# A change to a kernel

A Trainium2 kernel in raw Bass. Each change is traced through the code before it is run; then its result is given, and at the end why.

## The inputs

From the reference program:

~~~python
kernel_name = 'mk_xattn_ffn_d1_seqx_r8_2cee23'
~~~

The reference program's inputs, by name, type and shape:

~~~text
x: float32 [128, 64, 128]
ctx_1024: float32 [128, 64, 128]
mask_BxS2_bk0: bool [128, 64]
L0_xattn_Wq: float32 [128, 128]
L0_xattn_bq: float32 [128]
L0_xattn_Wk: float32 [128, 128]
L0_xattn_bk: float32 [128]
L0_xattn_Wv: float32 [128, 128]
L0_xattn_bv: float32 [128]
L0_xattn_Wo: float32 [128, 128]
L0_xattn_bo: float32 [128]
L0_ffn_wg1: float32 [128, 32]
L0_ffn_bg1: float32 [32]
L0_ffn_wg2: float32 [32, 8]
L0_ffn_w_in: float32 [8, 128, 256]
L0_ffn_w_out: float32 [8, 256, 128]
~~~

## The kernel

This version passes the check below. Parts that the changes do not touch are left out, as marked.

~~~python
import math
from contextlib import ExitStack
import numpy as np
import concourse.bass as bass
from concourse import mybir
F32 = mybir.dt.float32
F16 = mybir.dt.float16
U8 = mybir.dt.uint8
U32 = mybir.dt.uint32
ALU = mybir.AluOpType
ACT = mybir.ActivationFunctionType
AX = mybir.AxisListType.X
P = 128
B, L, D = 128, 64, 128
H = 16
DH = D // H
HH = H // 2
E, HID, G = 8, 256, 32
N = B * L
NT = N // P
U = 4
NS = NT // U
SCALE = float(DH) ** -0.5
NEG = 10000000.0
NEG_A, NEG_B = 4000.0, 2500.0
assert NEG_A * NEG_B == NEG
EPS = 1e-5
VM = 64
J = H // 2
KTOP = 2
PARTS = 2
SP_ = NS // PARTS
TP = N // PARTS
BT = 2
BLK = BT * P
REG = TP + BLK
NBP = (KTOP * TP + E * (BLK - 1)) // BLK
NB = PARTS * NBP
RW = D + E
CH = 9
RING = 5
RX = 6
RH = 3
RY = 4
RG = 6
TILES = NT // PARTS
def gathered_by():
    done, out = 0.0, []
    for t in range(NT):
        done = max(done, (t // TILES + 1) * NBP + 3.0) + 2.6 / BT
        out.append(math.ceil(done) + 1)
    return out
GATHERED_BY = gathered_by()
LAST_TABLE = 12
assert LAST_TABLE + RX + 1 < (PARTS - 1) * NBP
def position_encodings():
    half = D // 2
    periods = np.float32(1.0) / np.float32(10000.0) ** (np.arange(half, dtype=np.float32) / np.float32(half))
    angles = np.arange(L, dtype=np.float32)[:, None] * periods[None, :].astype(np.float32)
    return np.stack([np.sin(angles), np.cos(angles)], axis=-1).reshape(L, D).astype(np.float32)
def build(nc, x, ctxT, mask, wqT, bq, wkT, bk, wvT, bv, woT, bo, wg1, bg1, wg2, w_in, w_out, out):
    pe_c = nc.inline_tensor(np.ascontiguousarray(position_encodings().T), name="pe_t")
    ident_c = nc.inline_tensor(np.eye(P, dtype=np.float32), name="ident")
# ... lines 64 to 71 left out
    tri_c = nc.inline_tensor((np.arange(P)[:, None] < np.arange(P)[None, :]).astype(np.float16), name="before")
    region_c = nc.inline_tensor(np.tile(np.arange(PARTS * E, dtype=np.float32) * REG, (P, 1)), name="region")
    blocks_c = nc.inline_tensor(np.tile(np.repeat(np.arange(NBP, dtype=np.float32), E), (P, 1)), name="block_numbers")
    block_rows_c = nc.inline_tensor(
        np.tile(np.repeat(np.arange(NBP, dtype=np.float32) * BLK, E), (P, 1)), name="block_rows")
    up_to_c = nc.inline_tensor(np.tile(np.tril(np.ones((E, E), np.float32)).reshape(-1), (P, 1)), name="experts_up_to")
    experts_c = nc.inline_tensor(np.tile(np.arange(E, dtype=np.float32), (P, 1)), name="expert_numbers")
    pad_c = nc.inline_tensor(np.zeros((BLK, RW), np.float32), name="padding_rows")
    rows_d = nc.dram_tensor("routed_rows", [PARTS * E * REG, RW], F32, kind="Internal").ap()
    y_d = [nc.dram_tensor(f"expert_rows{p}", [NBP * BLK, D], F32, kind="Internal").ap() for p in range(PARTS)]
    x_r = x.rearrange("(t p) d -> p t d", p=P)
    out_r = out.rearrange("(t p) d -> p t d", p=P)
    with ExitStack() as ctx:
        def sb(name, shape, dt=F32):
            return ctx.enter_context(nc.sbuf_tensor(name, shape, dt))
        def sem(name):
            return ctx.enter_context(nc.semaphore(name))
        bank = [ctx.enter_context(nc.psum_tensor(f"bank{i}", [P, 512], F32)) for i in range(8)]
        W0, W1, SA, SB, PTA, PTB, XB, YB = bank
# ... lines 91 to 96 left out
        pe_s, ident = sb("pe_s", [P, L]), sb("ident_s", [P, P])
# ... lines 98 to 115 left out
        var1, shift1 = sb("var1", [P, U]), sb("shift1", [P, U])
        xT = sb("xT", [P, U * P])
        qT = sb("qT", [P, 2, U * P])
        kT = sb("kT", [P, 2, U * P])
        kx = sb("kx", [P, 2, HH, U * P])
        vx = sb("vx", [P, U, J, VM])
        sm = sb("sm", [P, 2, H, L])
        smax = sb("smax", [P, H])
        pt = sb("pt", [P, J, P])
        xo = sb("xo", [P, 4, P])
        rden = sb("rden", [P, J, 2])
        on = sb("on", [P, D])
        onT = sb("onT", [P, P])
        stat2, mv2 = sb("stat2", [P, U, 6]), sb("mv2", [P, U, 2])
        var2, rstd2, shift2 = sb("var2", [P, U]), sb("rstd2", [P, U]), sb("shift2", [P, U])
        rows = sb("rows", [P, 3, U, RW])
        xt2 = sb("xt2", [P, U * P])
        hid_s = sb("hid_s", [G, U * P])
        lg, ex, probs, left = (sb(n, [P, U, E]) for n in ("lg", "ex", "probs", "left"))
# ... lines 135 to 137 left out
        rank = sb("rank", [P, U, E])
        pos_all = sb("pos_all", [P, NT, KTOP])
        pos = sb("pos", [P, 3, KTOP, U], U32)
        (s_st2, s_mv2, s_va2, s_r2, s_xn2, s_rt, s_rte, s_rg, s_rge, s_rl, s_lg, s_lsh, s_rex, s_ch, s_sel, s_rank,
         s_pos, s_gate, s_pch, s_left, s_two) = (sem(n) for n in (
             "ln2_bn", "ln2_stats", "ln2_var_eps", "ln2_rstd", "rows_normed", "xn2_transposed", "xt2_ready",
             "hidden_in_psum", "hidden_ready", "logits_in_psum", "logits_copied", "logits_shifted", "logits_exp",
             "routing_chain", "selection_ready", "rank_in_psum", "positions_ready",
             "gates_written", "positions_chain", "two_largest_replaced", "two_largest_filled"))
        s_scat = [sem(f"rows_scattered{i}") for i in range(2)]
        s_w = sem("weights_in")
        s_x, s_cx, s_m = ([sem(f"{n}{i}") for i in range(RING)] for n in ("x_loaded", "ctx_loaded", "mask_loaded"))
        (s_zero, s_stat, s_xn, s_cp, s_neg, s_xt, s_xTs, s_k, s_kev, s_q, s_qev, s_v, s_vev, s_kz,
         s_sc, s_bqs, s_max, s_sub, s_exp, s_pt, s_ptev, s_pv, s_xev, s_tq, s_rden, s_norm, s_ont,
         s_ontev, s_y, s_xres, s_res, s_bvb, s_cv, s_cvec, s_r1, s_st1, s_cv_ps, s_va1, s_mh) = (sem(n) for n in (
             "zeroed", "ln1_stats", "xn_ready", "ctx_k_ready", "negmask_ready", "xT_in_psum", "xT_ready",
             "k_in_psum", "k2_ready", "q_in_psum", "q2_ready", "v_in_psum", "vx_ready", "kx_zeroed",
             "scores_in_psum", "bq_scaled", "row_max", "scores_shifted", "probs_ready", "pt_in_psum",
             "pt_ready", "pv_in_psum", "xo_ready", "o_in_psum", "rden_ready", "o_normed", "onT_in_psum",
             "onT_ready", "y_in_psum", "x_res_ready", "x1_ready",
             "bv_spread", "cvec_in_psum", "cvec_ready", "ln1_rstd", "ln1_bn", "bias_in_psum",
             "ln1_var_eps", "minus_half_set"))
        s_kx = [sem(f"keys_spread{i}") for i in range(2)]
        KXD = 16 * 2 * HH
        s_w2, s_w3 = sem("attention_constants_in"), sem("routing_constants_in")
        NW, NW2, NW3 = 6, 7, 10
        count = sb("count", [P, E])
        blocks_of, ends = sb("blocks_of", [P, E]), sb("ends", [P, E])
# ... lines 166 to 193 left out
        TBK, UBK, DBK = [SA, SB], [PTA, PTB], [XB, W0]
        def runs(s, lo=0, hi=NS - 1):
            return not isinstance(s, int) or lo <= s <= hi
        with nc.Block() as block:
            @block.sync
            def _(sp):
                def load_ctx(s):
                    sp.dma_start(ctx_in[:, s % RING, :], ctxT[:, s * (U * P):(s + 1) * (U * P)]).then_inc(s_cx[s % RING], 16)
                def load_x(s):
                    sp.dma_start(x_all[:, s * U:(s + 1) * U, :], x_r[:, s * U:(s + 1) * U, :]).then_inc(s_x[s % RING], 16)
                def load_mask(s):
                    for b in range(2):
                        src = mask[s * 2 * U:(s + 1) * 2 * U, :].rearrange("(u b) k -> b u k", b=2)[b]
                        sp.dma_start(mask_in[b * L:(b + 1) * L, s % RING, :, :], src.partition_broadcast(L)
                                     ).then_inc(s_m[s % RING], 16)
                def spread_keys(par):
                    for h in range(H):
                        rows_of_head = slice(h * DH, (h + 1) * DH)
                        sp.dma_start(kx[rows_of_head, par, h % HH, :], kT[rows_of_head, par, :]
                                     ).then_inc(s_kx[par], 16)
# ... lines 214 to 245 left out
                def pad_regions(p):
                    sp.wait_ge(s_tails, p + 1)
                    for e in range(E):
                        first = (p * E + e) * REG
                        at = nc.values_load(tails[0:1, p, e:e + 1], engines=[mybir.EngineType.SP], min_val=first,
                                            max_val=first + TP)
                        sp.dma_start(rows_d[bass.ds(at, BLK), :].rearrange("(p u) w -> p u w", u=BT), pad_s[:, :, :]
                                     ).then_inc(s_tail, 16)
                def body(s, i, par):
                    for u in range(U):
                        if u == 0 and s + 4 < NS:
                            load_ctx(s + 4)
                            load_x(s + 4)
                            load_mask(s + 4)
                        if u == 1 and s >= SP_ + 2 and (s - 2) % SP_ == 0:
                            pad_regions((s - 2) // SP_ - 1)
                        if u == 3 and s < NS - 2:
                            sp.wait_ge(s_kev, s + 3)
                            sp.wait_ge(s_sc, 8 * s + 8)
                            spread_keys(par)
                for s in range(NS):
# ... lines 267 to 289 left out
                def store_block(b):
                    sp.wait_ge(s_yb, b + 1)
                    sp.dma_start(y_d[b // NBP][b % NBP * BLK:(b % NBP + 1) * BLK, :].rearrange("(p u) d -> p u d", u=BT),
                                 yb[:, b % RY, :, :]).then_inc(s_yst[b % RY], 16)
                def store_tile(t):
                    sp.wait_ge(s_added, t + 1)
                    sp.dma_start(out_r[:, t, :], x_all[:, t, :]).then_inc(s_out, 16)
# ... lines 297 to 307 left out
                for t in range(NT):
                    if GATHERED_BY[t] + 1 >= NB:
                        store_tile(t)
                sp.wait_ge(s_out, 16 * NT)
            @block.tensor
            def _(pe):
                def t_x(s):
                    pe.wait_ge(s_xn, s + 1)
                    for u in range(U):
                        last = nc.tensor.transpose(W0[:, u * P:(u + 1) * P], xn[:, u, :], ident[:, :])
                    last.then_inc(s_xt, 1)
                def project_k(s):
                    pe.wait_ge(s_cp, s + 1)
                    nc.tensor.matmul(W1[:, :], wk_s[:, :], ctx_k[:, :], start=True, stop=True).then_inc(s_k, 1)
                def project_q(s):
                    pe.wait_ge(s_xTs, s + 1)
                    nc.tensor.matmul(W0[:, :], wq_s[:, :], xT[:, :], start=True, stop=True).then_inc(s_q, 1)
                def project_v(s):
                    pe.wait_ge(s_cx[s % RING], 16 * (s // RING + 1))
                    pe.wait_ge(s_qev, s + 1)
                    for u in range(U):
                        last = nc.tensor.matmul(W0[:, u * P:(u + 1) * P], ctx_in[:, s % RING, u * P:(u + 1) * P], wv_s[:, :],
                                                start=True, stop=True)
                    last.then_inc(s_v, 1)
                def scores(t, u, par, i=0, first=False):
                    if u == 0:
                        pe.wait_ge(s_kx[par], KXD * (i + 1))
                    if not first:
                        pe.wait_ge(s_sub, 2 * t)
                    for half in range(2):
                        r = slice(half * 64, half * 64 + 64)
# ... lines 339 to 343 left out
                    for half in range(2):
                        nc.tensor.matmul(S_bank[half][:, :].rearrange("p (h k) -> p h k", k=L), spread_s[:, :],
                                         negmask[:, par, u, :].unsqueeze(1).broadcast_to([P, HH, L]),
                                         start=False, stop=True).then_inc(s_sc, 1)
                def transpose_probs(t, u):
                    pr = sm[:, u % 2, :, :].rearrange("p h k -> p (h k)")
                    for j in range(J):
                        if j % 4 == 0:
                            pe.wait_ge(s_exp, 2 * t + j // 4 + 1)
                        last = nc.tensor.transpose(PT_bank[j // 4][:, (j % 4) * P:(j % 4 + 1) * P],
                                                   pr[:, j * P:(j + 1) * P], ident[:, :])
                        if j % 4 == 3:
                            last.then_inc(s_pt, 1)
                def values(t, u):
                    pe.wait_ge(s_ptev, 2 * t + 2)
                    for j in range(J):
                        o = VM * (j % 2)
                        last = nc.tensor.matmul(XB[o:o + VM, (j // 2) * P:(j // 2 + 1) * P], vx[:, u, j, :],
                                                pt[:, j, :], start=True, stop=True)
                    last.then_inc(s_pv, 1)
                def queries_to_rows(t):
                    pe.wait_ge(s_xev, t + 1)
                    for c in range(4):
                        last = nc.tensor.transpose(YB[:, c * P:(c + 1) * P], xo[:, c, :], ident[:, :])
                    last.then_inc(s_tq, 1)
                def transpose_o(t):
                    pe.wait_ge(s_norm, t + 1)
                    nc.tensor.transpose(YB[:, 0:P], on[:, :], ident[:, :]).then_inc(s_ont, 1)
                def project_o(t):
                    pe.wait_ge(s_ontev, t + 1)
                    nc.tensor.matmul(YB[:, P:2 * P], onT[:, :], wo_s[:, :], start=True, stop=True).then_inc(s_y, 1)
                pe.wait_ge(s_w, 16 * NW)
                project_k(0)
                t_x(0)
                project_q(0)
                pe.wait_ge(s_w2, 16 * NW2)
                pe.wait_ge(s_bvb, 1)
                nc.tensor.matmul(YB[:, 0:D], bvb_s[:, :], wo_s[:, :], start=True, stop=True).then_inc(s_cv_ps, 1)
                pe.wait_ge(s_kev, 1)
                project_k(1)
# ... lines 384 to 390 left out
                def transpose_rows(r, par):
                    pe.wait_ge(s_xn2, r + 1)
                    for u in range(U):
                        last = nc.tensor.transpose(W1[:, u * P:(u + 1) * P], rows[:, par, u, 0:D], ident[:, :])
                    last.then_inc(s_rt, 1)
                def gate_hidden(r):
                    pe.wait_ge(s_rte, r + 1)
                    nc.tensor.matmul(W1[0:G, :], wg1_s[:, :], xt2[:, :], start=True, stop=True).then_inc(s_rg, 1)
                def gate_logits(r):
                    pe.wait_ge(s_rge, r + 1)
                    for u in range(U):
                        last = nc.tensor.matmul(YB[:, 256 + u * E:256 + (u + 1) * E], hid_s[:, u * P:(u + 1) * P],
                                                wg2_s[:, :], start=True, stop=True)
                    last.then_inc(s_rl, 1)
                def rank_tokens(r):
                    pe.wait_ge(s_sel, r + 1)
                    o, n = 288, 288 + U * E
                    nc.tensor.matmul(YB[:, o:n], tri_s[:, :], sel16[:, :, :].rearrange("p u e -> p (u e)"),
                                     start=True, stop=False, skip_group_check=True)
                    for k in range(1, U):
                        nc.tensor.matmul(YB[:, o + k * E:n], ones16[:, :],
                                         sel16[:, 0:U - k, :].rearrange("p u e -> p (u e)"),
                                         start=False, stop=False, skip_group_check=True)
                    for u in range(U):
                        last = nc.tensor.matmul(YB[:, n:n + E], ones16[:, :], sel16[:, u, :],
                                                start=False, stop=(u == U - 1), skip_group_check=True)
                    last.then_inc(s_rank, 1)
                def body(s, i, par):
                    for u in range(U):
                        t = s * U + u
                        before = u or runs(s, 1)
                        transpose_probs(t, u)
                        if before:
                            if u > 1 or runs(s, 1):
                                pe.wait_ge(s_res, t - 1)
                            if u == 2 and runs(s, 2):
                                pe.wait_ge(s_lg, s - 1)
                            if u == 0 and runs(s, 3):
                                pe.wait_ge(s_pch, 6 * s - 16)
                            queries_to_rows(t - 1)
                        if u == 0 and runs(s, 0, NS - 2):
                            pe.wait_ge(s_vev, s + 1)
                            t_x(s + 1)
                        if u == 1 and runs(s, 0, NS - 2):
                            project_q(s + 1)
                        if u == 2 and runs(s, 0, NS - 3):
                            pe.wait_ge(s_kev, s + 2)
                            if runs(s, 2):
                                pe.wait_ge(s_rge, s - 1)
                            project_k(s + 2)
                        if u < 2 or runs(s, 0, NS - 2):
                            if u == 2:
                                pe.wait_ge(s_qev, s + 2)
                                pe.wait_ge(s_neg, s + 2)
                            scores(t + 2, (u + 2) % U, par if u < 2 else 1 - par, i if u < 2 else i + par)
                        if u == 0 and runs(s, 2):
                            if runs(s, 0, NS - 2):
                                pe.wait_ge(s_kev, s + 2)
                            transpose_rows(s - 2, par)
                        if before:
                            transpose_o(t - 1)
                        if u == 3 and runs(s, 0, NS - 2):
                            project_v(s + 1)
                        if u == 0:
                            pe.wait_ge(s_vev, s + 1)
                        values(t, u)
                        if before:
                            pe.wait_ge(s_ontev, t)
                            if u == 1 and runs(s, 2):
                                gate_logits(s - 2)
                            if u == 3 and runs(s, 2):
                                rank_tokens(s - 2)
                            project_o(t - 1)
                        if u == 0 and runs(s, 2):
                            gate_hidden(s - 2)
                for s in range(NS):
                    body(s, s // 2, s % 2)
                pe.wait_ge(s_res, NT - 1)
                pe.wait_ge(s_pos, NS - 2)
                queries_to_rows(NT - 1)
                transpose_rows(NS - 2, 0)
                transpose_o(NT - 1)
                gate_hidden(NS - 2)
                pe.wait_ge(s_ontev, NT)
                project_o(NT - 1)
                def expert_of(b):
                    return nc.values_load(table[0:1, 1, b:b + 1], engines=[mybir.EngineType.PE],
                                          min_val=0, max_val=E - 1)
                def transposes(b):
                    pe.wait_ge(s_xb[b % RX], 16 * (b // RX + 1))
                    if b > 1:
                        pe.wait_ge(s_bte, b - 1)
                    for u in range(BT):
                        last = nc.tensor.transpose(TBK[b % 2][:, u * P:(u + 1) * P], xb[:, b % RX, u, 0:D], ident[:, :])
                    last.then_inc(s_bt, 1)
                def up(b):
                    pe.wait_ge(s_wi[b % RX], 16 * (b // RX + 1))
                    pe.wait_ge(s_bte, b + 1)
                    if b > 1:
                        pe.wait_ge(s_gl, b - 1)
                    for c in range(2):
                        last = nc.tensor.matmul(UBK[b % 2][:, c * BLK:(c + 1) * BLK],
                                                wi[:, b % RX, c * P:(c + 1) * P],
                                                xbT[:, b % RH, :], start=True, stop=True)
                    last.then_inc(s_up, 1)
# ... lines 496 to 509 left out
                def last_gates(b):
                    if b == 0:
                        pe.wait_ge(s_res, NT)
                        gate_logits(NS - 2)
                    if b == 2:
                        pe.wait_ge(s_rge, NS - 1)
                        transpose_rows(NS - 1, 2)
                        pe.wait_ge(s_lg, NS - 1)
                        rank_tokens(NS - 2)
                    if b == 4:
# ... lines 520 to 523 left out
                    if b == 8:
                        pe.wait_ge(s_lg, NS)
                        rank_tokens(NS - 1)
                pe.wait_ge(s_wo, 16)
                pe.wait_ge(s_exp, 2 * NT)
                transposes(0)
                up(0)
# ... lines 531 to 539 left out
            def _(act):
                def k_evac(s, par):
                    act.wait_ge(s_k, s + 1)
                    nc.scalar.activation(kT[:, par, :], W1[:, :], ACT.Identity, bias=bk_s[:, :]).then_inc(s_kev, 1)
                def q_evac(s, par):
                    act.wait_ge(s_q, s + 1)
                    nc.scalar.activation(qT[:, par, :], W0[:, :], ACT.Identity, bias=bq_scaled[:, :],
                                         scale=SCALE).then_inc(s_qev, 1)
                def v_evac(s):
                    act.wait_ge(s_v, s + 1)
                    src = W0[:, :].rearrange("r (uj p c) -> r uj p c", p=2, c=DH)
                    dst = vx[:, :, :, :].rearrange("r u j m -> r (u j) m")
                    for b in range(2):
                        for p in range(2):
                            o = (2 * b + p) * DH
                            last = nc.scalar.activation(dst[p * 64:p * 64 + 64, :, o:o + DH],
                                                        src[b * 64:b * 64 + 64, :, p, :], ACT.Copy)
                    last.then_inc(s_vev, 1)
                def exps(t, u):
                    for half in range(2):
                        act.wait_ge(s_sub, 2 * t + half + 1)
                        heads = sm[:, u % 2, half * HH:(half + 1) * HH, :]
                        nc.scalar.activation(heads, heads, ACT.Exp).then_inc(s_exp, 1)
                def onT_evac(t):
                    act.wait_ge(s_ont, t + 1)
                    nc.scalar.activation(onT[:, :], YB[:, 0:P], ACT.Copy).then_inc(s_ontev, 1)
                for dst, src in ((pe_s[:, :], pe_c.ap()), (wk_s[:, :], wkT), (ident[:, :], ident_c.ap()), (wq_s[:, :], wqT),
                                 (bk_s[:, :], bk.rearrange("(p a) -> p a", a=1)),
                                 (bq_s[:, :], bq.rearrange("(p a) -> p a", a=1))):
                    act.dma_start(dst, src).then_inc(s_w, 16)
                for dst, src in ((spread_s[:, :], spread_c.ap()), (causal[:, :], causal_c.ap()),
                                 (wv_s[:, :], wvT), (ones_s[:, :], ones_c.ap()), (wo_s[:, :], woT)):
                    act.dma_start(dst, src).then_inc(s_w2, 16)
                def ln1_norm(s):
                    act.wait_ge(s_r1, s + 1)
                    for u in range(U):
                        last = nc.scalar.activation(xn[:, u, :], x_all[:, s * U + u, :], ACT.Identity,
                                                    bias=shift1[:, u:u + 1], scale=rstd1[:, u:u + 1])
                    last.then_inc(s_xn, 1)
                def ln2_norm(r, ir, par):
                    if runs(r, 2) and par < 2:
                        act.wait_ge(s_scat[par], 16 * KTOP * U * ir)
                    act.wait_ge(s_r2, r + 1)
                    for u in range(U):
                        last = nc.scalar.activation(rows[:, par, u, 0:D], x_all[:, r * U + u, :], ACT.Identity,
                                                    bias=shift2[:, u:u + 1], scale=rstd2[:, u:u + 1])
                    last.then_inc(s_xn2, 1)
                ln1_norm(0)
                act.wait_ge(s_w, 16 * NW)
                k_evac(0, 0)
                act.wait_ge(s_bqs, 1)
                q_evac(0, 0)
                act.wait_ge(s_xt, 1)
                ln1_norm(1)
                k_evac(1, 1)
                act.wait_ge(s_zero, 2)
                v_evac(0)
                exps(0, 0)
                act.wait_ge(s_w3, 16 * NW3)
                def xt2_evac(r):
                    act.wait_ge(s_rt, r + 1)
                    nc.scalar.activation(xt2[:, :], W1[:, :], ACT.Copy).then_inc(s_rte, 1)
                def gate_gelu(r):
                    act.wait_ge(s_rg, r + 1)
                    if runs(r, 1):
                        act.wait_ge(s_rl, r)
                    nc.scalar.activation(hid_s[:, :], W1[0:G, :], ACT.Gelu, bias=bg1_s[:, :]).then_inc(s_rge, 1)
                def gate_exp(r):
                    act.wait_ge(s_lsh, r + 1)
                    nc.scalar.activation(ex[:, :, :], lg[:, :, :], ACT.Exp).then_inc(s_rex, 1)
                def body(s, i, par):
                    for u in range(U):
                        t = s * U + u
                        for c in range(2):
                            act.wait_ge(s_pt, 2 * t + c + 1)
                            nc.scalar.activation(pt[:, 4 * c:4 * c + 4, :].rearrange("p j q -> p (j q)"),
                                                 PT_bank[c][:, :], ACT.Copy).then_inc(s_ptev, 1)
                        if u < U - 1 or runs(s, 0, NS - 2):
                            exps(t + 1, u + 1)
                        if u == 0 and runs(s, 2):
                            xt2_evac(s - 2)
                        if u == 2 and runs(s, 2):
                            gate_exp(s - 2)
                        if u or runs(s, 1):
                            onT_evac(t - 1)
                        if u == 2 and runs(s, 0, NS - 3):
                            act.wait_ge(s_kx[par], KXD * (i + 1))
                            k_evac(s + 2, par)
                        if u == 1 and runs(s, 0, NS - 2):
                            q_evac(s + 1, 1 - par)
                        act.wait_ge(s_pv, t + 1)
                        nc.scalar.activation(xo[:, :, :].rearrange("p c q -> p (c q)"), XB[:, :], ACT.Copy
                                             ).then_inc(s_xev, 1)
                        if u == 0 and runs(s, 2):
                            gate_gelu(s - 2)
                        if u == 2 and runs(s, 0, NS - 3):
                            act.wait_ge(s_xt, s + 2)
                            ln1_norm(s + 2)
                        if u == 3 and runs(s, 0, NS - 2):
                            v_evac(s + 1)
                        if u == 3 and runs(s, 1):
                            ln2_norm(s - 1, i - 1 + par, 1 - par)
                for s in range(NS):
                    body(s, s // 2, s % 2)
                xt2_evac(NS - 2)
                onT_evac(NT - 1)
                gate_gelu(NS - 2)
                def xbT_evac(b):
                    act.wait_ge(s_bt, b + 1)
                    if b >= RH:
                        act.wait_ge(s_up, b - RH + 1)
                    nc.scalar.activation(xbT[:, b % RH, :], TBK[b % 2][:, 0:BLK], ACT.Copy).then_inc(s_bte, 1)
                def gelus(b):
                    act.wait_ge(s_up, b + 1)
                    if b >= RH:
                        act.wait_ge(s_dn, b - RH + 1)
                    nc.scalar.activation(hb[:, b % RH, :, :].rearrange("p c q -> p (c q)"), UBK[b % 2][:, 0:2 * BLK],
                                         ACT.Gelu).then_inc(s_gl, 1)
                def last_gates(b):
                    if b == 0:
                        gate_exp(NS - 2)
                        ln2_norm(NS - 1, NS // 2 - 1, 2)
                    if b == 2:
                        xt2_evac(NS - 1)
                    if b == 4:
                        gate_gelu(NS - 1)
                    if b == 6:
                        gate_exp(NS - 1)
# ... lines 668 to 677 left out
            def _(dve):
                def ln1_stats(s):
                    dve.wait_ge(s_x[s % RING], 16 * (s // RING + 1))
                    for u in range(U):
                        last = nc.vector.bn_stats(stat1[:, u, :], x_all[:, s * U + u, :])
                    last.then_inc(s_st1, 1)
                def ln1_variance():
                    for u in range(U):
                        last = nc.vector.bn_aggr(mv1[:, u, :], stat1[:, u, :])
                    last.then_inc(s_stat, 1)
                def x_evac(s):
                    dve.wait_ge(s_xt, s + 1)
                    nc.vector.tensor_tensor(xT[:, :].rearrange("p (b k) -> p b k", k=L),
                                            W0[:, :].rearrange("p (b k) -> p b k", k=L),
                                            pe_s[:, :].unsqueeze(1).broadcast_to([P, 2 * U, L]), ALU.add
                                            ).then_inc(s_xTs, 1)
                def make_mask(s, par):
                    dve.wait_ge(s_m[s % RING], 32 * (s // RING + 1))
                    nc.vector.scalar_tensor_tensor(out=negmask[:, par, :, :], in0=mask_in[:, s % RING, :, :], scalar=-NEG_A,
                                                   in1=causal[:, :].unsqueeze(1).broadcast_to([P, U, L]),
                                                   op0=ALU.mult, op1=ALU.min).then_inc(s_neg, 1)
                def row_maxima(t):
                    for half in range(2):
                        dve.wait_ge(s_sc, 2 * t + half + 1)
                        nc.vector.reduce_max(smax[:, half * HH:(half + 1) * HH],
                                             S_bank[half][:, :].rearrange("p (h k) -> p h k", k=L), AX
                                             ).then_inc(s_max, 1)
                def subtract_maxima(t, u):
                    for half in range(2):
                        heads = slice(half * HH, (half + 1) * HH)
                        dve.wait_ge(s_max, 2 * t + half + 1)
                        nc.vector.tensor_tensor(sm[:, u % 2, heads, :],
                                                S_bank[half][:, :].rearrange("p (h k) -> p h k", k=L),
                                                smax[:, heads].unsqueeze(2).broadcast_to([P, HH, L]),
                                                ALU.subtract).then_inc(s_sub, 1)
                def normalise(t):
                    dve.wait_ge(s_tq, t + 1)
                    y = YB[:, :].rearrange("r (j m) -> r j m", m=VM)
                    nc.vector.reciprocal(rden[:, :, :], y[:, :, 4 * DH:4 * DH + 2]).then_inc(s_rden, 1)
                    dve.wait_ge(s_rden, t + 1)
                    for b in range(2):
                        r = slice(b * 64, b * 64 + 64)
                        last = nc.vector.tensor_tensor(
                            on[r, :].rearrange("r (j p c) -> r j p c", p=2, c=DH),
                            y[r, :, 2 * DH * b:2 * DH * (b + 1)].rearrange("r j (p c) -> r j p c", p=2),
                            rden[r, :, :].unsqueeze(3).broadcast_to([64, J, 2, DH]), ALU.mult)
                    last.then_inc(s_norm, 1)
                def residual(t):
                    dve.wait_ge(s_y, t + 1)
                    dve.wait_ge(s_xres, t // U + 1)
                    nc.vector.tensor_tensor(x_all[:, t, :], YB[:, P:2 * P], x_all[:, t, :], ALU.add).then_inc(s_res, 1)
                def ln2_stats(r):
                    dve.wait_ge(s_res, 4 * r + 4)
                    for u in range(U):
                        last = nc.vector.bn_stats(stat2[:, u, :], x_all[:, r * U + u, :])
                    last.then_inc(s_st2, 1)
                def ln2_variance():
                    for u in range(U):
                        last = nc.vector.bn_aggr(mv2[:, u, :], stat2[:, u, :])
                    last.then_inc(s_mv2, 1)
                def wide(v):
                    return v[:, :].unsqueeze(2).broadcast_to([P, U, E])
                def take_logits(r):
                    dve.wait_ge(s_rl, r + 1)
                    if runs(r, 1):
                        dve.wait_ge(s_rex, r)
                    nc.vector.tensor_copy(lg[:, :, :], YB[:, 256:256 + U * E].rearrange("p (u e) -> p u e", e=E)
                                          ).then_inc(s_lg, 1)
                    dve.wait_ge(s_lg, r + 1)
                    nc.vector.reduce_max(r_max[:, :], lg[:, :, :], AX).then_inc(s_ch, 1)
                    dve.wait_ge(s_ch, r * CH + 1)
                    nc.vector.tensor_tensor(lg[:, :, :], lg[:, :, :], wide(r_max), ALU.subtract).then_inc(s_lsh, 1)
                def gate_probs(r):
                    def link(n, ins):
                        ins.then_inc(s_ch, 1)
                        dve.wait_ge(s_ch, r * CH + n)
                    dve.wait_ge(s_rex, r + 1)
                    link(2, nc.vector.reduce_sum(r_sum[:, :], ex[:, :, :], AX))
                    link(3, nc.vector.reciprocal(r_inv[:, :], r_sum[:, :]))
                    link(4, nc.vector.tensor_tensor(probs[:, :, :], ex[:, :, :], wide(r_inv), ALU.mult))
                def find_two_largest(r):
                    for u in range(U):
                        nc.vector.max(largest[:, u, :], probs[:, u, :]).then_inc(s_ch, 1)
                    dve.wait_ge(s_ch, r * CH + 8)
                    nc.vector.tensor_copy(two_largest[:, :, 0:KTOP], largest[:, :, 0:KTOP]).then_inc(s_ch, 1)
                def select(r):
                    for u in range(U):
                        last = nc.vector.match_replace(left[:, u, :], two_largest[:, u, :], probs[:, u, :], -1.0)
                    last.then_inc(s_left, 1)
                    dve.wait_ge(s_left, r + 1)
                    nc.vector.tensor_tensor(sel16[:, :, :], left[:, :, :], probs[:, :, :], ALU.not_equal
                                            ).then_inc(s_sel, 1)
                    dve.wait_ge(s_sel, r + 1)
                def write_gates(r, ir, par):
                    if runs(r, 2) and par < 2:
                        dve.wait_ge(s_scat[par], 16 * KTOP * U * ir)
                    nc.vector.tensor_tensor(rows[:, par, :, D:D + E], sel16[:, :, :], probs[:, :, :], ALU.mult
                                            ).then_inc(s_gate, 1)
                def count_tokens(r):
                    dve.wait_ge(s_rank, r + 1)
                    run = run_s[:, r // SP_, :]
                    nc.vector.tensor_tensor(rank[:, :, :], YB[:, 288:288 + U * E].rearrange("p (u e) -> p u e", e=E),
                                            run.unsqueeze(1).broadcast_to([P, U, E]), ALU.add
                                            ).then_inc(s_pch, 1)
                    dve.wait_ge(s_pch, 6 * r + 1)
                    nc.vector.tensor_tensor(run, YB[:, 288 + U * E:288 + (U + 1) * E], run, ALU.add
                                            ).then_inc(s_pch, 1)
                def positions(r, par):
                    dve.wait_ge(s_pch, 6 * r + 2)
                    nc.vector.tensor_tensor(rank[:, :, :], rank[:, :, :], sel16[:, :, :], ALU.mult).then_inc(s_pch, 1)
                    dve.wait_ge(s_pch, 6 * r + 3)
                    first, second = (pos_all[:, r * U:(r + 1) * U, k] for k in range(KTOP))
                    nc.vector.reduce_max(first, rank[:, :, :], AX).then_inc(s_pch, 1)
                    nc.vector.reduce_sum(second, rank[:, :, :], AX).then_inc(s_pch, 1)
                    dve.wait_ge(s_pch, 6 * r + 5)
                    nc.vector.tensor_tensor(second, second, first, ALU.subtract).then_inc(s_pch, 1)
                    dve.wait_ge(s_pch, 6 * r + 6)
                    nc.vector.tensor_copy(pos[:, par, :, :],
                                          pos_all[:, r * U:(r + 1) * U, :].rearrange("p u k -> p k u")).then_inc(s_pos, 1)
                def over_blocks(v, n=NBP):
                    return v.unsqueeze(1).broadcast_to([P, n, E])
                def over_experts(v, n=NBP):
                    return v.unsqueeze(2).broadcast_to([P, n, E])
                def table_links(n, p):
                    return 15 * p + n
                def count_blocks(p):
                    nc.vector.tensor_copy(tails[:, p, :], run_s[:, p, :]).then_inc(s_tails, 1)
                    nc.vector.tensor_tensor(count[:, :], run_s[:, p, :], region_s[:, p, :], ALU.subtract).then_inc(s_tab, 1)
                    dve.wait_ge(s_tab, table_links(1, p))
                    nc.vector.tensor_tensor(skipped[:, :, :], block_rows[:, :, :], over_blocks(count[:, :]), ALU.is_lt
                                            ).then_inc(s_tab, 1)
                    dve.wait_ge(s_tab, table_links(2, p))
                    nc.vector.reduce_sum(blocks_of[:, :], skipped[:, :, :].rearrange("p b e -> p e b"), AX).then_inc(s_tab, 1)
                    dve.wait_ge(s_tab, table_links(3, p))
                    nc.vector.tensor_tensor(up_to_x[:, :, :], up_to[:, :, :], over_blocks(blocks_of[:, :], E), ALU.mult
                                            ).then_inc(s_tab, 1)
                def experts_of_blocks(p):
                    dve.wait_ge(s_tab, table_links(4, p))
                    nc.vector.reduce_sum(ends[:, :], up_to_x[:, :, :], AX).then_inc(s_tab, 1)
                    dve.wait_ge(s_tab, table_links(5, p))
                    nc.vector.tensor_tensor(past[:, :, :], over_blocks(ends[:, :]), blocks_s[:, :, :], ALU.is_le
                                            ).then_inc(s_tab, 1)
                    dve.wait_ge(s_tab, table_links(6, p))
                    nc.vector.reduce_sum(of_block[:, :], past[:, :, :], AX).then_inc(s_tab, 1)
                    nc.vector.tensor_tensor(skipped[:, :, :], past[:, :, :], over_blocks(blocks_of[:, :]), ALU.mult
                                            ).then_inc(s_tab, 1)
                def rows_of_blocks(p):
                    dve.wait_ge(s_tab, table_links(8, p))
                    nc.vector.reduce_sum(start_of[:, :], skipped[:, :, :], AX).then_inc(s_tab, 1)
                    nc.vector.tensor_scalar(active[:, :], of_block[:, :], float(E), None, ALU.is_lt).then_inc(s_tab, 1)
                    nc.vector.tensor_scalar(row_f[:, :], of_block[:, :], float(REG), None, ALU.mult).then_inc(s_tab, 1)
                    dve.wait_ge(s_tab, table_links(11, p))
                    nc.vector.tensor_tensor(start_of[:, :], blocks_s[:, :, 0], start_of[:, :], ALU.subtract).then_inc(s_tab, 1)
                    nc.vector.tensor_tensor(of_block[:, :], of_block[:, :], active[:, :], ALU.mult).then_inc(s_tab, 1)
# ... lines 832 to 845 left out
                def steps_of_experts(p):
                    nc.vector.tensor_tensor(delta[:, :], ends[:, :], blocks_of[:, :], ALU.subtract).then_inc(s_step, 1)
                    dve.wait_ge(s_step, 4 * p + 1)
                    nc.vector.scalar_tensor_tensor(out=delta[:, :], in0=delta[:, :], scalar=float(BLK),
                                                   in1=region_s[:, p, :], op0=ALU.mult, op1=ALU.subtract).then_inc(s_step, 1)
                    dve.wait_ge(s_step, 4 * p + 2)
                    nc.vector.tensor_tensor(step[:, p, 1:E], delta[:, 1:E], delta[:, 0:E - 1], ALU.subtract
                                            ).then_inc(s_step, 1)
                    nc.vector.tensor_copy(step[:, p, 0:1], delta[:, 0:1]).then_inc(s_step, 1)
# ... lines 855 to 879 left out
                dve.wait_ge(s_w, 16 * NW)
                nc.vector.tensor_scalar(bq_scaled[:, :], bq_s[:, :], SCALE, None, ALU.mult).then_inc(s_bqs, 1)
                x_evac(0)
                dve.wait_ge(s_w2, 16 * NW2)
# ... lines 884 to 895 left out
                dve.wait_ge(s_cv_ps, 1)
                nc.vector.tensor_tensor(cvec[:, :], YB[:, 0:D], bo_s[:, :], ALU.add).then_inc(s_cvec, 1)
                dve.wait_ge(s_w3, 16 * NW3)
                def body(s, i, par):
                    for u in range(U):
# ... lines 901 to 904 left out
                        if after:
                            if u or runs(s, 1):
                                dve.wait_ge(s_pt, 2 * t)
                            row_maxima(t + 1)
                        if u > 1 or runs(s, 1):
# ... lines 910 to 973 left out
                def choose(r, ir, par):
                    take_logits(r)
                    gate_probs(r)
                    find_two_largest(r)
                    dve.wait_ge(s_ch, r * CH + 9)
                    select(r)
                    write_gates(r, ir, par)
                def last_gates(b):
# ... lines 982 to 988 left out
                    if b == 8:
                        count_tokens(NS - 1)
                        positions(NS - 1, 2)
                        dve.wait_ge(s_pch, 6 * NS)
                        count_blocks(PARTS - 1)
                    if b == 9:
# ... lines 995 to 1015 left out
                def gated(b):
                    dve.wait_ge(s_gt, b + 1)
                    if b >= RY:
                        dve.wait_ge(s_yst[b % RY], 16 * (b // RY))
                    dve.wait_ge(s_dn, b + 1)
                    nc.vector.tensor_tensor(yb[:, b % RY, :, :],
                                            DBK[b % 2][:, 0:BT * D].rearrange("p (u d) -> p u d", d=D),
                                            gate[:, b % RH, :].unsqueeze(2).broadcast_to([P, BT, D]), ALU.mult
                                            ).then_inc(s_yb, 1)
                def add_expert_rows(t):
                    g = t % RG
                    dve.wait_ge(s_ga[g], 16 * KTOP * (t // RG + 1))
                    nc.vector.tensor_tensor(x_all[:, t, :], x_all[:, t, :], gathered[:, g, 0, :], ALU.add
                                            ).then_inc(s_pair, 1)
                    dve.wait_ge(s_pair, t + 1)
                    nc.vector.tensor_tensor(x_all[:, t, :], x_all[:, t, :], gathered[:, g, 1, :], ALU.add
                                            ).then_inc(s_added, 1)
# ... lines 1033 to 1044 left out
                def add_positions(s):
                    pool.wait_ge(s_cx[s % RING], 16 * (s // RING + 1))
                    if s:
                        pool.wait_ge(s_k, s)
                    nc.gpsimd.tensor_tensor(ctx_k[:, :].rearrange("p (b k) -> p b k", k=L),
                                            ctx_in[:, s % RING, :].rearrange("p (b k) -> p b k", k=L), pe_s[:, :].unsqueeze(1).broadcast_to([P, 2 * U, L]),
                                            ALU.add).then_inc(s_cp, 1)
                def rstd_1(s):
                    pool.wait_ge(s_stat, s + 1)
                    if runs(s, 1):
                        pool.wait_ge(s_xn, s)
                    nc.gpsimd.tensor_tensor(var1[:, :], mv1[:, :, 1], eps_s[:, :], ALU.add).then_inc(s_va1, 1)
                    nc.gpsimd.tensor_tensor(shift1[:, :], mv1[:, :, 0], minus_one[:, :], ALU.mult).then_inc(s_va1, 1)
                    pool.wait_ge(s_va1, 3 * s + 2)
                    nc.gpsimd.tensor_tensor(rstd1[:, :], var1[:, :], minus_half[:, :], ALU.pow).then_inc(s_va1, 1)
                    pool.wait_ge(s_va1, 3 * s + 3)
                    nc.gpsimd.tensor_tensor(shift1[:, :], shift1[:, :], rstd1[:, :], ALU.mult).then_inc(s_r1, 1)
                def residual_bias(s):
                    pool.wait_ge(s_xn, s + 1)
                    v = x_all[:, s * U:(s + 1) * U, :]
                    nc.gpsimd.tensor_tensor(v, v, cvec[:, :].unsqueeze(1).broadcast_to([P, U, D]), ALU.add
                                            ).then_inc(s_xres, 1)
# ... lines 1067 to 1081 left out
                def rstd_2(r):
                    pool.wait_ge(s_mv2, r + 1)
                    if runs(r, 1):
                        pool.wait_ge(s_xn2, r)
                    nc.gpsimd.tensor_tensor(var2[:, :], mv2[:, :, 1], eps_s[:, :], ALU.add).then_inc(s_va2, 1)
                    nc.gpsimd.tensor_tensor(shift2[:, :], mv2[:, :, 0], minus_one[:, :], ALU.mult).then_inc(s_va2, 1)
                    pool.wait_ge(s_va2, 3 * r + 2)
                    nc.gpsimd.tensor_tensor(rstd2[:, :], var2[:, :], minus_half[:, :], ALU.pow).then_inc(s_va2, 1)
                    pool.wait_ge(s_va2, 3 * r + 3)
                    nc.gpsimd.tensor_tensor(shift2[:, :], shift2[:, :], rstd2[:, :], ALU.mult).then_inc(s_r2, 1)
                def rows_complete(r):
                    pool.wait_ge(s_gate, r + 1)
                    pool.wait_ge(s_xn2, r + 1)
                    pool.wait_ge(s_pos, r + 1)
                def scatter_rows(buf, tiles):
                    for u in tiles:
                        for k in range(KTOP):
                            nc.gpsimd.indirect_dma_start(
                                out=rows_d, out_offset=bass.IndirectOffsetOnAxis(ap=pos[:, buf, k, u:u + 1], axis=0),
                                in_=rows[:, buf, u, :], in_offset=None).then_inc(s_scat[min(buf, 1)], 16)
                def body(s, i, par):
                    for u in range(U):
                        if u == 0:
                            if runs(s, 3):
                                rows_complete(s - 3)
                                scatter_rows(1 - par, (0, 1))
                        if u == 1:
                            if runs(s, 0, NS - 3):
                                rstd_1(s + 2)
                            if runs(s, 3):
                                scatter_rows(1 - par, (2,))
                        if u == 2:
                            if runs(s, 1):
                                rstd_2(s - 1)
                            if runs(s, 3):
                                scatter_rows(1 - par, (3,))
                        if u == 3 and runs(s, 0, NS - 4):
                            add_positions(s + 3)
                        if u == 3 and runs(s, 0, NS - 2):
                            residual_bias(s + 1)
# ... lines 1122 to 1147 left out
def kernel(x, ctx_1024, mask_BxS2_bk0, L0_xattn_Wq, L0_xattn_bq, L0_xattn_Wk, L0_xattn_bk, L0_xattn_Wv, L0_xattn_bv,
# ... lines 1149 to 1151 left out
    def laid(a, *shape):
        a = np.asarray(a)
        return np.ascontiguousarray(a.reshape(shape) if shape else a)
    def turned(a):
        return np.ascontiguousarray(np.asarray(a).T)
# ... lines 1157 to 1168 left out
    ins = [nc.dram_tensor(n, a.shape, mybir.dt.from_np(a.dtype), kind="ExternalInput").ap() for n, a in arrays.items()]
    out = nc.dram_tensor("out", [N, D], F32, kind="ExternalOutput").ap()
# ... lines 1171 to 1174 left out
~~~

## The check

Each version is built for the chip and then run in the instruction-level simulator with its race detector on. The run must end, and the outputs must be finite and agree with the reference within bounds. A version can fail by a data race, a semaphore race, a deadlock, NaN or inf, wrong values, a read of memory that it has not written, or a refusal by the build. The simulator fills memory that was never written with NaN and refuses most reads of bytes that still belong to an earlier tile.

## Change 1, to the kernel above

~~~diff
--- before.py
+++ after.py
@@ -25,7 +25,7 @@
 NEG_A, NEG_B = 4000.0, 2500.0
 assert NEG_A * NEG_B == NEG
 EPS = 1e-5
-VM = 64
+VM = 4 * DH + 2
 J = H // 2
 KTOP = 2
 PARTS = 2
@@ -122,7 +122,6 @@
         sm = sb("sm", [P, 2, H, L])
         smax = sb("smax", [P, H])
         pt = sb("pt", [P, J, P])
-        xo = sb("xo", [P, 4, P])
         rden = sb("rden", [P, J, 2])
         on = sb("on", [P, D])
         onT = sb("onT", [P, P])
@@ -148,12 +147,12 @@
         s_w = sem("weights_in")
         s_x, s_cx, s_m = ([sem(f"{n}{i}") for i in range(RING)] for n in ("x_loaded", "ctx_loaded", "mask_loaded"))
         (s_zero, s_stat, s_xn, s_cp, s_neg, s_xt, s_xTs, s_k, s_kev, s_q, s_qev, s_v, s_vev, s_kz,
-         s_sc, s_bqs, s_max, s_sub, s_exp, s_pt, s_ptev, s_pv, s_xev, s_tq, s_rden, s_norm, s_ont,
+         s_sc, s_bqs, s_max, s_sub, s_exp, s_pt, s_ptev, s_pv, s_rden, s_norm, s_ont,
          s_ontev, s_y, s_xres, s_res, s_bvb, s_cv, s_cvec, s_r1, s_st1, s_cv_ps, s_va1, s_mh) = (sem(n) for n in (
              "zeroed", "ln1_stats", "xn_ready", "ctx_k_ready", "negmask_ready", "xT_in_psum", "xT_ready",
              "k_in_psum", "k2_ready", "q_in_psum", "q2_ready", "v_in_psum", "vx_ready", "kx_zeroed",
              "scores_in_psum", "bq_scaled", "row_max", "scores_shifted", "probs_ready", "pt_in_psum",
-             "pt_ready", "pv_in_psum", "xo_ready", "o_in_psum", "rden_ready", "o_normed", "onT_in_psum",
+             "pt_ready", "pv_in_psum", "rden_ready", "o_normed", "onT_in_psum",
              "onT_ready", "y_in_psum", "x_res_ready", "x1_ready",
              "bv_spread", "cvec_in_psum", "cvec_ready", "ln1_rstd", "ln1_bn", "bias_in_psum",
              "ln1_var_eps", "minus_half_set"))
@@ -355,17 +354,12 @@
                         if j % 4 == 3:
                             last.then_inc(s_pt, 1)
                 def values(t, u):
+                    pe.wait_ge(s_norm, t)
                     pe.wait_ge(s_ptev, 2 * t + 2)
                     for j in range(J):
-                        o = VM * (j % 2)
-                        last = nc.tensor.matmul(XB[o:o + VM, (j // 2) * P:(j // 2 + 1) * P], vx[:, u, j, :],
-                                                pt[:, j, :], start=True, stop=True)
+                        last = nc.tensor.matmul(XB[:, j * VM:(j + 1) * VM], pt[:, j, :], vx[:, u, j, :],
+                                                start=True, stop=True)
                     last.then_inc(s_pv, 1)
-                def queries_to_rows(t):
-                    pe.wait_ge(s_xev, t + 1)
-                    for c in range(4):
-                        last = nc.tensor.transpose(YB[:, c * P:(c + 1) * P], xo[:, c, :], ident[:, :])
-                    last.then_inc(s_tq, 1)
                 def transpose_o(t):
                     pe.wait_ge(s_norm, t + 1)
                     nc.tensor.transpose(YB[:, 0:P], on[:, :], ident[:, :]).then_inc(s_ont, 1)
@@ -420,14 +414,6 @@
                         t = s * U + u
                         before = u or runs(s, 1)
                         transpose_probs(t, u)
-                        if before:
-                            if u > 1 or runs(s, 1):
-                                pe.wait_ge(s_res, t - 1)
-                            if u == 2 and runs(s, 2):
-                                pe.wait_ge(s_lg, s - 1)
-                            if u == 0 and runs(s, 3):
-                                pe.wait_ge(s_pch, 6 * s - 16)
-                            queries_to_rows(t - 1)
                         if u == 0 and runs(s, 0, NS - 2):
                             pe.wait_ge(s_vev, s + 1)
                             t_x(s + 1)
@@ -448,6 +434,12 @@
                                 pe.wait_ge(s_kev, s + 2)
                             transpose_rows(s - 2, par)
                         if before:
+                            if u > 1 or runs(s, 1):
+                                pe.wait_ge(s_res, t - 1)
+                            if u == 2 and runs(s, 2):
+                                pe.wait_ge(s_lg, s - 1)
+                            if u == 0 and runs(s, 3):
+                                pe.wait_ge(s_pch, 6 * s - 16)
                             transpose_o(t - 1)
                         if u == 3 and runs(s, 0, NS - 2):
                             project_v(s + 1)
@@ -467,7 +459,6 @@
                     body(s, s // 2, s % 2)
                 pe.wait_ge(s_res, NT - 1)
                 pe.wait_ge(s_pos, NS - 2)
-                queries_to_rows(NT - 1)
                 transpose_rows(NS - 2, 0)
                 transpose_o(NT - 1)
                 gate_hidden(NS - 2)
@@ -627,9 +618,6 @@
                             k_evac(s + 2, par)
                         if u == 1 and runs(s, 0, NS - 2):
                             q_evac(s + 1, 1 - par)
-                        act.wait_ge(s_pv, t + 1)
-                        nc.scalar.activation(xo[:, :, :].rearrange("p c q -> p (c q)"), XB[:, :], ACT.Copy
-                                             ).then_inc(s_xev, 1)
                         if u == 0 and runs(s, 2):
                             gate_gelu(s - 2)
                         if u == 2 and runs(s, 0, NS - 3):
@@ -711,8 +699,8 @@
                                                 smax[:, heads].unsqueeze(2).broadcast_to([P, HH, L]),
                                                 ALU.subtract).then_inc(s_sub, 1)
                 def normalise(t):
-                    dve.wait_ge(s_tq, t + 1)
-                    y = YB[:, :].rearrange("r (j m) -> r j m", m=VM)
+                    dve.wait_ge(s_pv, t + 1)
+                    y = XB[:, 0:J * VM].rearrange("r (j m) -> r j m", m=VM)
                     nc.vector.reciprocal(rden[:, :, :], y[:, :, 4 * DH:4 * DH + 2]).then_inc(s_rden, 1)
                     dve.wait_ge(s_rden, t + 1)
                     for b in range(2):
~~~

### Trace

1. The diff in order.
 - `VM` goes from 64 to `4 * DH + 2` = 34. This touches the `vx` shape [128, 4, 8, VM] and the view `y`.
 - The buffer `xo` is removed.
 - The semaphores `s_xev` and `s_tq` are removed from both the tuple and the name list.
 - `values` gets `pe.wait_ge(s_norm, t)`. Its output becomes `XB[:, j * VM:(j + 1) * VM]` with `pt` stationary and `vx` moving. `queries_to_rows` is removed.
 - In the PE body, three waits (`s_res`, `s_lg`, `s_pch`) move from before `queries_to_rows(t - 1)` to before `transpose_o(t - 1)`.
 - In the PE tail, the call `queries_to_rows(NT - 1)` is removed.
 - In the ACT body, `act.wait_ge(s_pv, t + 1)` and the XB to xo copy are removed.
 - In `normalise`, the wait becomes `s_pv` and the view `y` reads XB columns 0 to 271.

2. `VM` and the name lists. DH = 128/16 = 8, so VM = 34. In `v_evac`, o = (2b+p)*8 runs 0, 8, 16, 24, and `o:o + DH` ends at 32. Columns 32 and 33 are left for the denominators that `y[:, :, 4 * DH:4 * DH + 2]` reads. The fill of those columns and the zeroes is in left-out lines (behind `s_zero`), so their bounds cannot be checked. Two variables and two strings leave the semaphore lists, at matching places. SBUF use shrinks.

3. The operands of `values`. The Trainium skill (TensorE page) gives `lhsT.T @ rhs`. `pt[:, j, :]` is [2 heads x 64 keys, 128 queries] and `vx[:, u, j, :]` is [2 heads x 64 keys, 34], so the output is [128 queries, 34]. Eight of these fill 272 fp32 columns, 1088 bytes of a 2048-byte bank. The old path placed head pair j at column 64j + m of YB; the new one places it at 34j + m of XB, and `normalise` uses m=VM. Both agree. Each matmul is its own group with `start=True`. A later start clears bits, not data, and none of these matmuls accumulates, so the earlier columns survive.

4. Reuse of XB. Can `values(t)` overwrite XB while `normalise(t-1)` still reads it? `pe.wait_ge(s_norm, t)` asks for t completed normalisations, that is 0 to t-1. At t=0 it is trivial; at t=1 it needs `normalise(0)`, whose `s_pv` of 1 comes from the earlier `values(0)`. At t=63 `transpose_o(62)` has already waited for 63. No cycle appears. In the expert phase XB is `DBK[0]`; `transpose_o(NT - 1)` waits for `s_norm` at NT on the PE queue before any block work, which closes that reuse too.

5. Reuse of `on`. Does `normalise(t)` overwrite `on` while `transpose_o(t-1)` reads it? It waits for `s_pv` at t+1, set by `values(t)`, which the PE issues after `transpose_o(t - 1)` in the same iteration. The skill's TensorE page says matmuls complete in program order, so that read is over.

6. YB and the moved waits. The first YB write in an iteration is now `transpose_o(t - 1)`, and the waits stand directly ahead of it.
 - For t=6 (s=1, u=2) it asks `s_res` for 5, so `residual(4)` has left YB.
 - At s=2, u=2, `s_lg` at 1 covers `take_logits(0)`.
 - At s=3, u=0, `s_pch` at 2 covers both YB reads of `count_tokens(0)`.
 - The ops between the old and new places write W0, W1, SA and SB, not YB.
 The order inside the DVE body is partly left out, so its position of `take_logits` against `residual` is not judged.

7. The tail. `s_res` at NT-1 and `s_pos` at NS-2 still precede `transpose_o(NT - 1)`, and that call waits for `s_norm` at NT by itself. This place closes.

8. The removed ACT block. Its wait `act.wait_ge(s_pv, t + 1)` held every later ACT instruction until `values(t)` had finished. Which later ACT writes relied on it?
 - The `pt` copies of t+1 wait for `s_pt` at 2t+3. `transpose_probs(t + 1)` is issued after `values(t)`, so in-order PE completion covers `pt`.
 - `gate_gelu` waits for `s_rg` and `s_rl`; it writes `hid_s`, which `values` does not read.
 - `ln1_norm(s + 2)` writes `xn` and waits for `s_xt`.
 - `v_evac(s + 1)` at u == 3 writes `vx`, which `values` reads. This one needs a full trace.

9. `vx` across super-steps. `vx` is `[P, U, J, VM]`, with no parity dimension: super-step s+1 overwrites super-step s. Each activation of `v_evac` writes through `"r u j m -> r (u j) m"`, so all four u slots. Take s=0, u=3, t=3.
 - PE order: `transpose_probs(3, 3)`, `scores` for t=5, the waits, `transpose_o(2)`, `project_v(1)` (which ends `last.then_inc(s_v, 1)`, taking `s_v` to 2), and only then `values(3, 3)`, which reads `vx[:, 3, j, :]`.
 - ACT order: the two `pt` copies for t=3, `exps(4, 0)`, `onT_evac(2)` (waits for `s_ont` at 3), then `v_evac(1)`, whose only wait is `act.wait_ge(s_v, s + 1)`, that is `s_v` at 2.
 `s_v` reaches 2 before `values(3, 3)` is issued, so it says nothing about that read.

10. Is there another edge from `values(3, 3)` to `v_evac(1)`?
 - `s_ptev` goes the other way, from ACT to PE.
 - `exps(4, 0)` waits for `s_sub` at 10, which comes from scores and maxima of tile 4, issued by the PE in an earlier iteration.
 - `s_ont` at 3 comes from `transpose_o(2)`, ahead of `values(3, 3)`.
 - `pe.wait_ge(s_vev, s + 1)` exists only at u == 0 and protects the new read from the new write, not the old read.
 - The DVE's `s_pv` wait in `normalise(3)` leads to `s_norm` and then to `transpose_o(3)`, one iteration later on the PE and after `v_evac(1)` on ACT.
 The ACT body is printed whole for these lines, so no unseen wait stands between. The old wait for `s_pv` at 4 was the edge. Without it, `v_evac(1)` writes `vx[:, 3]` while `values(3, 3)` may be reading it. The two are close in time: both become ready around the end of `project_v(1)`. The same pair recurs at every s from 0 to NS-2.

11. Ranking. The arithmetic, the shapes, XB, `on`, `pt` and YB all close on printed lines. The `vx` write against the read by the last tile of each super-step has no ordering, first met at s=0, t=3. Values could also come out wrong if ACT overtakes the PE, but the unordered pair exists on every schedule, and the detector would be expected to report it first. The forecast is a data race on `vx`.

Verdict before the run: it fails with a data race (chance of passing: 4 in 100).

### Result

The version failed with a data race.

~~~text
RaceCondition: Single-core race (core 0)
WRITE(vx) without proper synchronization with prior op READ(vx) which is PE instruction #120, but this WRITE is only synchronized with PE instructions through #119.
Prior Instruction I-3686 :  PE Matmult wait:S[pt_ready]>=8 out=[dt.float32@bank6_set:[[512, 128], [1, 34]]] in=[dt.float32@vx_set+816:[[1088, 128], [1, 34]], dt.float32@pt_set:[[1024, 128], [1, 128]]] start_tensor_calc=True stop_tensor_calc=True tile_size=(128, 128) tile_position=(0, 0) 
Current Instruction I-9332 : ACT Activation wait:S[v_in_psum]>=2 out=[dt.float32@vx_set:[[1088, 64], [34, 32], [1, 8]]] in=[dt.float32@bank0_set:[[512, 64], [16, 32], [1, 8]], 0, 1, 0] func=ActivationFunctionType.Copy 
~~~

## Trying a fix

Steps 8 to 10 found this fault. The read is `values(3, 3)`, j=0: offset 816 = 3*8*34, and `pt_ready` 8 is 2*3+2. The write is `v_evac(1)`, with `v_in_psum` 2. A repair must make `v_evac(s)` wait until `s_pv` reaches U*s.

~~~diff
--- before.py
+++ after.py
@@ -539,4 +539,5 @@
                 def v_evac(s):
                     act.wait_ge(s_v, s + 1)
+                    act.wait_ge(s_pv, U * s)
                     src = W0[:, :].rearrange("r (uj p c) -> r uj p c", p=2, c=DH)
                     dst = vx[:, :, :, :].rearrange("r u j m -> r (u j) m")
~~~

For `v_evac(1)` the count of 4 includes `values(3, 3)`, and `values(4, 0)` waits for `s_vev` at 2, so the reads and writes of `vx` alternate. No cycle appears: `values(3, 3)` needs `s_ptev` at 8 and `s_norm` at 3, both reached without `v_evac(1)`. At s=0 the count is zero. The left-out fill of columns 32 and 33 and the left-out order of the DVE body remain the main risks. Chance of passing: 83 in 100.

The patched version passed the check.

The pass confirms that the added wait orders `v_evac(s)` behind the last read of `vx`; the patched version was not run on a chip. It cures the fault, and every removed copy stays removed. The wait on `s_pv` is not the only repair, although the text before the run says "must". With a parity dimension on `vx`, as `kT` has, `v_evac(s + 1)` would write the half last read in super-step s-1, and those reads stand ahead of `project_v(s + 1)` in the PE queue, so `s_v` would cover them. The forecast's two risks, on left-out lines, did not show.

## Why change 1 failed

The deciding rule is the Trainium skill's, on its architecture overview page: engines run independently, and unsynced access to the same memory is a real hazard. Before the change, the wait ahead of the copy into `xo` protected `vx` too, because it stood before `v_evac(s + 1)` in the ACT stream. A chip could multiply the last tile's probabilities by the next super-step's values. That was not run.

The trace in hindsight. The forecast before the run was right, and the order that steps 9 and 10 find missing is the one the report names. Both steps misname one call: `exps(t + 1, u + 1)` at t=3, u=3 is `exps(4, 4)`, not `exps(4, 0)`. It uses the same half of `sm`, so the argument stands. Step 10 also passes over the left-out DVE lines, but whatever they hold, the wait for `s_sub` at 10 can carry no edge from `values(3, 3)` to `v_evac(1)`: `scores` for t=5, ahead of `values(3, 3)` on the PE, itself waits for `s_sub` at 10. The report, which finds the write synchronised only through PE instruction #119, shows that no such edge exists. Step 2 left open the fill of columns 32 and 33, and step 6 the DVE order, both on left-out lines. The failing run does not settle them. The patched version's pass does, for the simulator only.

To carry over. When a semaphore wait is removed, with or without the instruction behind it, check every later access on that in-order engine, and what that engine's later signals order elsewhere, for a conflict that only that wait had covered. Here it was single-buffered `vx`, whose refill waited only for `project_v`, the PE work ahead of its last read.
